# Rework of the start-up phase: row broadcast of f2 by DMA, split load of x, early packing of the first row block, reordered preparation and deviation steps

A Trainium2 kernel in raw Bass, reviewed for correctness before it was run.

## The reference

~~~python
import numpy as np
import jax
import jax.numpy as jnp
def _softmax(x, axis=-1):
    return jax.nn.softmax(x, axis=axis)
def _gelu(x):
    return jax.nn.gelu(x, approximate=True)
def _silu(x):
    return jax.nn.silu(x)
def _sigmoid(x):
    return jax.nn.sigmoid(x)
def _layernorm(x, axis=-1, eps=1e-5):
    m = jnp.mean(x, axis=axis, keepdims=True)
    v = jnp.var(x, axis=axis, keepdims=True)
    return (x - m) / jnp.sqrt(v + eps)
def _scatter_add(tgt, idx, src, axis=0):
    return tgt.at[idx].add(src)
def _segment_sum(src, seg, n):
    return jax.ops.segment_sum(src, seg, n)
kernel_name = 'mk_adj_resnorm_d2_adj_128_a2e952'
def setup_inputs(seed: int = 0):
    np.random.seed(seed)
    _w = jnp.asarray
    def _rec_inputs():
        import jax
        import jax.numpy as jnp
        _gk = jax.random.key(seed)
        x = -0.000929 + 1 * jax.random.normal(jax.random.fold_in(_gk, 1), (8192, 128), jnp.float32)
        _a = jax.random.bernoulli(jax.random.fold_in(_gk, 2), 0.000976562, (8192, 8192))
        _af = _a.astype(jnp.float32)
        adj = _af
        return x, adj
    x, adj = _rec_inputs()
    def _L0_gnn_setup():
        import jax, jax.numpy as jnp
        import numpy as np
        N, EMB, HID = (8192, 128, 128)
        key = jax.random.key(seed)
        k1, k2, k3, k4, k5, k6, k7, k8 = jax.random.split(key, 8)
        inlayer = jax.random.normal(k1, (N, EMB), dtype=jnp.float32)
        inlayer2 = jax.random.normal(k2, (N, 2 * EMB), dtype=jnp.float32)
        adj_mat = jax.random.randint(k3, (N, N), 0, 2).astype(jnp.float32)
        W1 = jax.random.normal(k4, (HID, 2 * EMB), dtype=jnp.float32) / np.sqrt(2 * EMB)
        w2 = jax.random.normal(k5, (HID,), dtype=jnp.float32) / np.sqrt(HID)
        b2 = jax.random.normal(k6, (), dtype=jnp.float32) * 0.01
        w3 = jax.random.normal(k7, (HID,), dtype=jnp.float32) / np.sqrt(HID)
        b3 = jax.random.normal(k8, (), dtype=jnp.float32) * 0.01
        return {'inlayer': inlayer, 'inlayer2': inlayer2, 'adj_mat': adj_mat, 'W1': W1, 'w2': w2, 'b2': b2, 'w3': w3, 'b3': b3}
    _L0_gnn_all = _L0_gnn_setup()
    _L0_gnn_in = {k: v for k, v in _L0_gnn_all.items() if k in ('inlayer2', 'W1', 'w2', 'b2', 'w3', 'b3', )}
    del _L0_gnn_all
    def _L1_gnn_setup():
        import jax, jax.numpy as jnp
        import numpy as np
        V0, V1, C = (64, 128, 128)
        V = V0 * V1
        key = jax.random.key(seed)
        ks = jax.random.split(key, 8)
        x = jax.random.normal(ks[0], (V, C), dtype=jnp.float32)
        edge_index = jax.random.randint(ks[1], (2, 100), 0, V)
        L = jnp.zeros((2, 2), dtype=jnp.float32)
        mass = jax.random.uniform(ks[2], (V,), dtype=jnp.float32) + 0.5
        evals0 = jax.random.uniform(ks[3], (V0,), dtype=jnp.float32) * 2.0
        evals1 = jax.random.uniform(ks[4], (V1,), dtype=jnp.float32) * 2.0
        evecs = jax.random.normal(ks[5], (V, V), dtype=jnp.float32) / np.float32(np.sqrt(V))
        diffusion_time = jax.random.uniform(ks[6], (2, C), dtype=jnp.float32)
        return {'x': x, 'edge_index': edge_index, 'L': L, 'mass': mass, 'evals0': evals0, 'evals1': evals1, 'evecs': evecs, 'diffusion_time': diffusion_time}
    _L1_gnn_all = _L1_gnn_setup()
    _L1_gnn_in = {k: v for k, v in _L1_gnn_all.items() if k in ('edge_index', 'L', 'mass', 'evals0', 'evals1', 'diffusion_time', )}
    del _L1_gnn_all
    return {
        "x": x,
        "adj": adj,
        "L0_gnn_inlayer2": _L0_gnn_in["inlayer2"],
        "L0_gnn_W1": _L0_gnn_in["W1"],
        "L0_gnn_w2": _L0_gnn_in["w2"],
        "L0_gnn_b2": _L0_gnn_in["b2"],
        "L0_gnn_w3": _L0_gnn_in["w3"],
        "L0_gnn_b3": _L0_gnn_in["b3"],
        "L1_gnn_edge_index": _L1_gnn_in["edge_index"],
        "L1_gnn_L": _L1_gnn_in["L"],
        "L1_gnn_mass": _L1_gnn_in["mass"],
        "L1_gnn_evals0": _L1_gnn_in["evals0"],
        "L1_gnn_evals1": _L1_gnn_in["evals1"],
        "L1_gnn_diffusion_time": _L1_gnn_in["diffusion_time"],
    }
def reference(x, adj, L0_gnn_inlayer2, L0_gnn_W1, L0_gnn_w2, L0_gnn_b2, L0_gnn_w3, L0_gnn_b3, L1_gnn_edge_index, L1_gnn_L, L1_gnn_mass, L1_gnn_evals0, L1_gnn_evals1, L1_gnn_diffusion_time):
    import jax
    import jax.numpy as jnp
    def _L0_gnn_ref(inlayer, inlayer2, adj_mat, W1, w2, b2, w3, b3):
        import jax, jax.numpy as jnp
        import numpy as np
        N, EMB, HID = (8192, 128, 128)
        in_fts = jnp.einsum('ne,he->nh', inlayer2, W1)
        f1 = in_fts @ w2 + b2
        f2 = in_fts @ w3 + b3
        logits = f1[:, None] + f2[None, :]
        logits = adj_mat * logits
        bias_mat = -1000000000.0 * (1.0 - (adj_mat > 0).astype(jnp.float32))
        coefs = jax.nn.softmax(jax.nn.leaky_relu(logits, 0.01) + bias_mat, axis=1)
        vals = coefs @ inlayer
        return vals
    def _L1_gnn_ref(x, edge_index, L, mass, evals0, evals1, evecs, diffusion_time):
        import jax, jax.numpy as jnp
        import numpy as np
        V0, V1, C = (64, 128, 128)
        V = V0 * V1
        x_spec = evecs.T @ (x * mass[:, None])
        e0 = jnp.exp(-evals0[:, None] * diffusion_time[0][None, :])
        e1 = jnp.exp(-evals1[:, None] * diffusion_time[1][None, :])
        diffusion_coefs = (e0[:, None, :] * e1[None, :, :]).reshape(V0 * V1, C)
        x_diffuse = evecs @ (diffusion_coefs * x_spec)
        return x_diffuse
    x = _layernorm(x + _L0_gnn_ref(x, L0_gnn_inlayer2, adj, L0_gnn_W1, L0_gnn_w2, L0_gnn_b2, L0_gnn_w3, L0_gnn_b3), axis=-1)
    x = _layernorm(x + _L1_gnn_ref(x, L1_gnn_edge_index, L1_gnn_L, L1_gnn_mass, L1_gnn_evals0, L1_gnn_evals1, adj, L1_gnn_diffusion_time), axis=-1)
    return x
_drawn_inputs = setup_inputs
def setup_inputs(seed=0):
    import zlib
    import numpy as np
    out = dict(_drawn_inputs(seed))
    spreads = {'L1_gnn_L': (0.0, 0.1)}
    factors = {}
    for name, (base, spread) in spreads.items():
        noise = np.random.default_rng([zlib.crc32(name.encode()), seed]).standard_normal(out[name].shape)
        drawn = base * np.exp(spread * noise) if base else spread * noise
        out[name] = jnp.asarray(drawn.astype(out[name].dtype))
    for name, factor in factors.items():
        out[name] = (out[name] * factor).astype(out[name].dtype)
    return out
~~~

## The kernel before

This version passed the check below.

Parts that the change does not touch are left out, as marked.

~~~python
import concourse.bass as bass
from concourse import mybir
from contextlib import ExitStack
P = 128
def build(nc, adj, x, in2T, W1, w32, b32, mass_t, evals0, evals1, dt_rows, out):
    fp32, bf16, fp16 = mybir.dt.float32, mybir.dt.bfloat16, mybir.dt.float16
    fp8, u8, u16 = mybir.dt.float8e4, mybir.dt.uint8, mybir.dt.uint16
    ALU, ACT, AX = mybir.AluOpType, mybir.ActivationFunctionType, mybir.AxisListType
    N, C = x.shape
    EMB2 = in2T.shape[0]
    KE = EMB2 // P
    T = N // P
    BT = 8
    BW = BT * P
    NB = T // BT
    FW = 512
    FC = N // FW
    NC = NB // 2
    LEAD = 3
    LB = 4
    HB = NB // 2
    Z = 2 * (C + 1)
    ZL = C + 1
    LO = 2.0 ** 11
    ZS = 2.0 ** 6
    YS = 2.0 ** 8
    GS = 2.0 ** -2
    EPS = 1e-5
    SLOPE = 0.01
    EDGE = 0x3F80
    EDGE8 = 1.875
    G = NB
    PI = 8
    NPC = T // PI
    RING = 4
    adjT8 = nc.dram_tensor("adjT8", (T, P, T * P), u8, kind="Internal").ap()
    adj8 = nc.dram_tensor("adj8", (T, P, T * P), u8, kind="Internal").ap()
    adj8_g = adj8.rearrange("t p (g j) -> g t p j", g=G)
    x1_d = nc.dram_tensor("x1_d", (T, P, C), fp32, kind="Internal").ap()
    f_d = nc.dram_tensor("f_d", (2, N), fp32, kind="Internal").ap()
# ... lines 41 to 44 left out
    with ctx:
        def sb(name, shape, dt):
            return ctx.enter_context(nc.sbuf_tensor(name, shape, dt))
        def sem(name):
            return ctx.enter_context(nc.semaphore(name))
# ... lines 50 to 100 left out
        dts = sb("dts", [P, 2, C], fp32)
        e1 = sb("e1", [P, C], fp32)
        xt = sb("xt", [P, 2, C], fp32)
        u = sb("u", [P, ZL], fp32)
# ... lines 105 to 111 left out
        bank = [ctx.enter_context(nc.psum_tensor(f"bank{k}", [P, 512], fp32)) for k in range(8)]
        tp = [bank[4 + k][:, :].bitcast(bf16) for k in range(4)]
        tp_u16 = [bank[4 + k][:, :].bitcast(u16) for k in range(4)]
        tp_hi8 = [bank[4 + k][:, :].bitcast(fp8).rearrange("p (j h) -> p j h", h=2)[:, :, 1] for k in range(4)]
        f_bank = [bank[k][0:2, :] for k in (0, 2, 3)]
        def acc(ib_par, m):
            return bank[2 * ib_par + m][:, 0:Z]
        weights_loaded, consts_loaded, x_loaded = map(sem, ("weights_loaded", "consts_loaded", "x_loaded"))
        in2_loaded = [sem(f"in2_loaded{k}") for k in range(NB)]
        ident_step, ones_ready = sem("ident_step"), sem("ones_ready")
        v_summed, v_ready, f_summed, f_rows_ready, top_step, top_spread, f_stored, fT_loaded, f_turned = map(
            sem, ("v_summed", "v_ready", "f_summed", "f_rows_ready", "top_step", "top_spread", "f_stored",
                  "fT_loaded", "f_turned"))
        f2_spread, spread_by_act, spread_by_dve = map(sem, ("f2_spread", "spread_by_act", "spread_by_dve"))
        mean_summed, mean_ready, dve_prep, act_prep = map(sem, ("mean_summed", "mean_ready", "dve_prep", "act_prep"))
        zt_ready = [sem(f"zt_ready{m}") for m in range(2)]
        zhi_ready, zlo_ready = sem("zhi_ready"), sem("zlo_ready")
        adj_loaded = [sem(f"adj_loaded{k}") for k in range(NC)]
        pack_ready = sem("pack_ready")
        pack_stored = [sem(f"pack_stored{k}") for k in range(2)]
        label_ready, transposed, labT_ready, aT_ready, masks_ready, multiplied = map(sem, (
            "label_ready", "transposed", "labT_ready", "aT_ready", "masks_ready", "multiplied"))
        aT_stored = [sem(f"aT_stored{k}") for k in range(2)]
        xt_loaded = [sem(f"xt_loaded{k}") for k in range(2)]
        x1_stored = [sem(f"x1_stored{k}") for k in range(2)]
        fin, sd_ready, y_step = sem("fin"), sem("sd_ready"), sem("y_step")
        piece_loaded = [sem(f"piece_loaded{k}") for k in range(RING)]
        piece_used = sem("piece_used")
        lo_ready, spec_step, e_arg_ready, e_ready, zh2_ready, z2_ready = map(sem, (
            "lo_ready", "spec_step", "e_arg_ready", "e_ready", "zh2_ready", "z2_ready"))
        slab_loaded = [sem(f"slab_loaded{k}") for k in range(RING)]
        rows_done, lo3_ready, fin3, sd3_ready = map(sem, ("rows_done", "lo3_ready", "fin3", "sd3_ready"))
        xr_loaded = [sem(f"xr_loaded{k}") for k in range(2)]
        out_stored = [sem(f"out_stored{k}") for k in range(2)]
        FIN = 13
        FIN3 = 6
        SPEC = 4
        YST = 3
        block = ctx.enter_context(nc.Block())
        def ab(t, shape):
            return t.to_broadcast(shape)
        waits_passed = {n: sem(f"waits_passed_{n}") for n in ("sp", "pool", "dve", "pe")}
        def passed(eng, name):
            eng.sem_inc(waits_passed[name], 1)
        @block.sync
        def _(sp):
            sp.dma_start(w1s[:, :], W1).then_inc(weights_loaded, 16)
            sp.dma_start(w32s[:, :], w32).then_inc(weights_loaded, 16)
            sp.dma_start(b32s[:, :], b32).then_inc(weights_loaded, 16)
            for s in range(NB):
                sp.dma_start(in2[:, :, s * BW:(s + 1) * BW],
                             in2T[:, s * BW:(s + 1) * BW].rearrange("(k p) n -> p k n", p=P)
                             ).then_inc(in2_loaded[s], 16)
            sp.dma_start(x_all, x.rearrange("(t p) c -> p t c", p=P)).then_inc(x_loaded, 16)
            def load_adj(ib, c):
                sp.dma_start(stage[:, 2 * c:2 * c + 2, :],
                             adj_t[ib, :, 2 * c * BW:(2 * c + 2) * BW].rearrange("p (b j) -> p b j", b=2)
                             ).then_inc(adj_loaded[c], 16)
            sp.wait_ge(f_rows_ready, FC)
            sp.dma_start(f_d, f_rows).then_inc(f_stored, 16)
            sp.wait_ge(f_stored, 16)
            sp.dma_start(fT, f_d.rearrange("r (t p) -> t r p", p=P)).then_inc(fT_loaded, 16)
            for c in range(NC):
                load_adj(0, c)
            def row_block(ib, last):
                for c in range(NC):
                    sp.wait_ge(label_ready, NB * ib + 2 * c + 2)
                    passed(sp, "sp")
                    sp.wait_ge(pack_ready, NC * ib + c + 1)
                    passed(sp, "sp")
                    if not last:
                        load_adj(ib + 1, c)
                    if c % 2 == 1:
                        sp.dma_start(adj8[ib, :, c // 2 * HB * BW:(c // 2 + 1) * HB * BW], packed[:, c // 2, :]
                                     ).then_inc(pack_stored[c // 2], 16)
            row_block(0, False)
            with sp.Fori(1, T - 1) as ib:
                row_block(ib, False)
            row_block(T - 1, True)
            sp.wait_ge(label_ready, NB * T)
            def load_piece(g, k, reuse):
                if reuse:
                    sp.wait_ge(piece_used, NPC * g + k - RING + 1)
                passed(sp, "sp")
                sp.dma_start(piece_b[:, k % RING],
                             adj8_g[g, k * PI:(k + 1) * PI].rearrange("t p j -> p t j")
                             ).then_inc(piece_loaded[k % RING], 16)
            for k in range(NPC):
                if k == NPC - 1:
                    for h in range(2):
                        sp.wait_ge(pack_stored[h], 16 * T)
                elif k == 0:
                    sp.wait_ge(pack_stored[0], 16 * (T - 1))
                load_piece(0, k, k >= RING)
            with sp.Fori(1, G) as g:
                for k in range(NPC):
                    load_piece(g, k, True)
# ... lines 209 to 245 left out
        def _(pool):
            pool.memset(ident[:, :], 0.0).then_inc(ident_step, 1)
            pool.memset(identf[:, :], 0.0).then_inc(ident_step, 1)
            pool.memset(inv_n[:, :], 1.0 / N).then_inc(ones_ready, 1)
            pool.memset(ones[:, :], 1.0).then_inc(ones_ready, 1)
            pool.memset(eps[:, :], EPS).then_inc(ones_ready, 1)
            pool.wait_ge(ident_step, 2)
            for m in (ident, identf):
                pool.affine_select(out=m[:, :], in_=m[:, :], compare_op=ALU.not_equal, fill=1.0,
                                   base=0, pattern=[[-1, P]], channel_multiplier=1).then_inc(ident_step, 1)
            pool.dma_start(mass[:, :], mass_t).then_inc(consts_loaded, 16)
            pool.dma_start(ev0[:, :], evals0.partition_broadcast(P)).then_inc(consts_loaded, 16)
            pool.dma_start(ev1[:, :], evals1).then_inc(consts_loaded, 16)
            pool.dma_start(dts[:, :, :], dt_rows.partition_broadcast(P)).then_inc(consts_loaded, 16)
            pool.wait_ge(x_loaded, 16)
            pool.wait_ge(dve_prep, 6)
            for h in range(NB):
                for m in range(2):
                    if h >= 1:
                        pool.wait_ge(zlo_ready, 2 * h + m - 1)
                    pool.tensor_tensor(zt[:, m], x_all[:, h * BT:(h + 1) * BT, :],
                                       wj[:, m, h * BT:(h + 1) * BT].unsqueeze(2).to_broadcast([P, BT, C]),
                                       ALU.mult).then_inc(zt_ready[m], 1)
            def load_xt(ib, par, first):
                if not first:
                    pool.wait_ge(fin, FIN * (ib - 2) + 9)
                pool.dma_start(xt[:, par, :], x_t[ib]).then_inc(xt_loaded[par], 16)
            def store_x1(ib, par):
                pool.wait_ge(fin, FIN * ib + FIN)
                passed(pool, "pool")
                pool.dma_start(x1_d[ib], x1[:, par, :]).then_inc(x1_stored[par], 16)
            def y_of(ib, par, first=False):
                if not first:
                    pool.wait_ge(y_step, YST * ib)
                pool.wait_ge(fin, FIN * ib + FIN)
                pool.tensor_tensor(ym[:, :], x1[:, par, :], ab(mass[:, bass.ds(ib, 1)], [P, C]), ALU.mult
                                   ).then_inc(y_step, 1)
                pool.wait_ge(y_step, YST * ib + 1)
                pool.tensor_copy(y[:, ib, 0:C], ym[:, :]
                                 ).then_inc(y_step, 1)
                pool.wait_ge(y_step, YST * ib + 2)
                pool.tensor_tensor(y[:, ib, C:2 * C], ym[:, :], y[:, ib, 0:C], ALU.subtract
                                   ).then_inc(y_step, 1)
            pool.wait_ge(zlo_ready, 2 * NB)
            def pack(ib, c, first):
                pool.wait_ge(adj_loaded[c], 16 * ib + 16)
                if c % 2 == 0 and not first:
                    pool.wait_ge(pack_stored[c // 2], 16 * ib)
                passed(pool, "pool")
                pool.affine_select(out=packed[:, c // 2, c % 2 * 2 * BW:(c % 2 + 1) * 2 * BW], in_=adj_b[:, c, :],
                                   compare_op=ALU.not_equal, fill=0, base=1, pattern=[[0, 2 * BW]],
                                   channel_multiplier=0).then_inc(pack_ready, 1)
            def row_block(ib, par, first=False):
                pack(ib, 0, False)
                pack(ib, 1, False)
                load_xt(ib, par, first)
                pack(ib, 2, False)
                pack(ib, 3, False)
                store_x1(ib - 1, 1 - par)
                if first:
                    pool.wait_ge(mean_ready, 1)
                y_of(ib - 1, 1 - par, first)
            for c in range(NC):
                pack(0, c, True)
            load_xt(0, 0, True)
            row_block(1, 1, True)
            with pool.Fori(1, T // 2) as q:
                for par in range(2):
                    row_block(2 * q + par, par)
            store_x1(T - 1, 1)
            y_of(T - 1, 1)
        @block.scalar
        def _(act):
            def spread(s):
                act.wait_ge(f2_spread, s + 1)
                act.wait_ge(f_stored, 16)
                act.activation(f2row[:, s * FW:(s + 1) * FW], bank[4 + s % 4][:, :], ACT.Copy
                               ).then_inc(spread_by_act, 1)
            for s in range(4):
                spread(s)
            act.wait_ge(dve_prep, 2)
            act.activation(wj[:, 0, :], f2s[:, :], ACT.Exp).then_inc(act_prep, 1)
            act.activation(wj[:, 1, :], f2s[:, :], ACT.Exp, scale=SLOPE).then_inc(act_prep, 1)
            act.wait_ge(dve_prep, 4)
            act.activation(row_pos[:, 0, :], tmp_a[:, :], ACT.Exp, scale=1.0 - SLOPE).then_inc(act_prep, 1)
            act.activation(row_neg[:, 0, :], tmp_b[:, :], ACT.Exp, scale=SLOPE - 1.0).then_inc(act_prep, 1)
            act.wait_ge(dve_prep, 7)
            act.activation(e1[:, :], e1[:, :], ACT.Exp, scale=-1.0).then_inc(act_prep, 1)
            for s in range(FC - 4, FC):
                spread(s)
            def split_high(h, m):
                act.wait_ge(zt_ready[m], h + 1)
                act.activation(z[:, h * BT:(h + 1) * BT, m, 0:C], zt[:, m], ACT.Copy, scale=1.0 / LO
                               ).then_inc(zhi_ready, 1)
            def bank_out(ib, b, first):
                n = NB * ib + b
                act.wait_ge(transposed, n + 1)
                if not (first and b < 2):
                    act.wait_ge(masks_ready, n - 1)
                if not first and b % HB == 0:
                    act.wait_ge(aT_stored[b // HB], 16 * ib)
                act.activation(labT[:, b % 2, :], tp_u16[b % 4], ACT.Copy).then_inc(labT_ready, 1)
                dst = aT_half[:, b // HB, (b % HB) * BW:(b % HB + 1) * BW].bitcast(fp8)
                act.activation(dst, tp_hi8[b % 4], ACT.Copy, scale=1.0 / EDGE8, saturate=False
                               ).then_inc(aT_ready, 1)
            def store_aT(ib, h):
                act.wait_ge(aT_ready, NB * ib + HB * (h + 1))
                act.dma_start(adjT8[ib, :, h * HB * BW:(h + 1) * HB * BW], aT_half[:, h, :]
                              ).then_inc(aT_stored[h], 16)
            def deviation(ib):
                act.wait_ge(fin, FIN * ib + 11)
                act.activation(sd[:, :], mv[:, 1:2], ACT.Sqrt, bias=eps[:, :]).then_inc(sd_ready, 1)
            def row_block(ib, first):
                for b in range(NB):
                    bank_out(ib, b, first)
                    if b == 0 and not first:
                        store_aT(ib - 1, 1)
                    if b == HB:
                        store_aT(ib, 0)
                    if b == NB - 1 and not first:
                        deviation(ib - 1)
            for h in range(NB):
                for m in range(2):
                    split_high(h, m)
                if h >= 1:
                    bank_out(0, h - 1, True)
                if h == HB + 1:
                    store_aT(0, 0)
            bank_out(0, NB - 1, True)
            act.wait_ge(ones_ready, 3)
            with act.Fori(1, T) as ib:
                row_block(ib, False)
            store_aT(T - 1, 1)
            deviation(T - 1)
            def group(g, par, first):
                act.wait_ge(piece_used, NPC * g + NPC)
                if not first:
                    act.wait_ge(spec_step, SPEC * g)
                for k in range(4):
                    act.activation(wide_f[0][:, 2 * k:2 * k + 2, :],
                                   bank[4 - 4 * par + k][:, :].rearrange("p (t c) -> p t c", t=2)[:, :, C:2 * C],
                                   ACT.Copy, scale=1.0 / (YS * EDGE8)).then_inc(lo_ready, 1)
                act.wait_ge(e_arg_ready, g + 1)
                act.activation(wide_f[1], wide_f[1], ACT.Exp, scale=-1.0).then_inc(e_ready, 1)
                act.wait_ge(spec_step, SPEC * g + 3)
                act.activation(z2[:, bass.ds(g * BT, BT), 0:C], wide_f[0], ACT.Copy, scale=GS
                               ).then_inc(zh2_ready, 1)
                act.wait_ge(spec_step, SPEC * g + 4)
                act.activation(z2[:, bass.ds(g * BT, BT), C:2 * C], wide_f[2], ACT.Copy, scale=LO
                               ).then_inc(z2_ready, 1)
            for par in range(2):
                group(par, par, par == 0)
            with act.Fori(1, G // 2) as q:
                for par in range(2):
                    group(2 * q + par, par, False)
            def finish(ib, k):
                act.wait_ge(rows_done, ib + 1)
                act.activation(u[:, 0:C], bank[4 + k][:, C:2 * C], ACT.Copy, scale=1.0 / (LO * GS)
                               ).then_inc(lo3_ready, 1)
                act.wait_ge(fin3, FIN3 * ib + 4)
                act.activation(sd[:, :], mv[:, 1:2], ACT.Sqrt, bias=eps[:, :]).then_inc(sd3_ready, 1)
            for k in range(RING):
                finish(k, k)
            with act.Fori(1, T // RING) as q:
                for k in range(RING):
                    finish(RING * q + k, k)
        @block.vector
        def _(dve):
            dve.wait_ge(v_summed, 1)
            dve.tensor_copy(v32[:, :, :], bank[1][:, 0:2 * KE].rearrange("p (k w) -> p k w", k=KE)
                            ).then_inc(v_ready, 1)
            dve.wait_ge(weights_loaded, 48)
            def chunk_top(s):
                dve.wait_ge(f_rows_ready, s + 1)
                dve.reduce_max(tops[:, s:s + 1], f_rows[0:1, s * FW:(s + 1) * FW], axis=AX.X).then_inc(top_step, 1)
            for s in range(FC):
                dve.wait_ge(f_summed, s + 1)
                dve.tensor_scalar(f_rows[:, s * FW:(s + 1) * FW], f_bank[s % 3], b32s[:, :], None, ALU.add
                                  ).then_inc(f_rows_ready, 1)
                if s >= 1:
                    chunk_top(s - 1)
            chunk_top(FC - 1)
            dve.wait_ge(top_step, FC)
            dve.reduce_max(top1[:, :], tops[:, :], axis=AX.X).then_inc(top_step, 1)
            dve.wait_ge(top_spread, 1)
            dve.tensor_copy(F2[:, :], bank[1][:, 2 * KE:2 * KE + 1]).then_inc(dve_prep, 1)
            dve.wait_ge(dve_prep, 1)
            dve.wait_ge(f_turned, 1)
            f2, f1 = bank[3][:, 0:T], bank[3][:, T:2 * T]
            dve.tensor_scalar(f2s[:, :], f2, F2[:, :], None, ALU.subtract).then_inc(dve_prep, 1)
            dve.tensor_scalar(tmp_a[:, :], f1, F2[:, :], 0.0, ALU.add, ALU.min).then_inc(dve_prep, 1)
            dve.tensor_scalar(tmp_b[:, :], f1, F2[:, :], 0.0, ALU.add, ALU.max).then_inc(dve_prep, 1)
            dve.tensor_scalar(nf1[:, :], f1, -1.0, None, ALU.mult).then_inc(dve_prep, 1)
            def spread(s):
                dve.wait_ge(f2_spread, s + 1)
                dve.tensor_copy(f2row[:, s * FW:(s + 1) * FW], bank[4 + s % 4][:, :]).then_inc(spread_by_dve, 1)
            for s in range(4, 8):
                spread(s)
            dve.wait_ge(act_prep, 2)
            dve.tensor_scalar(wj[:, :, :], wj[:, :, :], ZS * LO, None, ALU.mult).then_inc(dve_prep, 1)
            dve.wait_ge(consts_loaded, 64)
            dve.tensor_scalar(e1[:, :], dts[:, 1, :], ev1[:, :], None, ALU.mult).then_inc(dve_prep, 1)
            dve.tensor_scalar(mass[:, :], mass[:, :], YS, None, ALU.mult).then_inc(dve_prep, 1)
            dve.wait_ge(dve_prep, 6)
            for m in range(2):
                dve.tensor_scalar(z[:, :, m, C], wj[:, m, :], 1.0 / LO, None, ALU.mult).then_inc(dve_prep, 1)
            dve.wait_ge(dve_prep, 10)
            for m in range(2):
                dve.scalar_tensor_tensor(z[:, :, m, C + ZL], z[:, :, m, C], -LO, wj[:, m, :], ALU.mult, ALU.add
                                         ).then_inc(dve_prep, 1)
            for s in range(8, FC - 4):
                spread(s)
            dve.wait_ge(act_prep, 4)
            for r in (row_pos, row_neg):
                dve.tensor_scalar(r[:, 1, :], r[:, 0, :], 1.0 / (ZS * LO), None, ALU.mult).then_inc(dve_prep, 1)
            dve.wait_ge(dve_prep, 14)
            for r in (row_pos, row_neg):
                dve.tensor_scalar(r[:, 0, :], r[:, 0, :], 1.0 / ZS, None, ALU.mult).then_inc(dve_prep, 1)
            def table_low(h, m):
                dve.wait_ge(zhi_ready, 2 * h + m + 1)
                dve.scalar_tensor_tensor(z[:, h * BT:(h + 1) * BT, m, ZL:ZL + C],
                                         z[:, h * BT:(h + 1) * BT, m, 0:C], -LO, zt[:, m], ALU.mult, ALU.add
                                         ).then_inc(zlo_ready, 1)
            def make_label(ib, b, fresh):
                if b % 2 == 0:
                    dve.wait_ge(adj_loaded[b // 2], 16 * ib + 16)
                dve.scalar_tensor_tensor(label[:, b % LB, :], f2row[:, b * BW:(b + 1) * BW], nf1[:, bass.ds(ib, 1)],
                                         adj_hi[:, b, :], ALU.is_gt, ALU.add).then_inc(label_ready, 1)
            def masks(ib, b, fresh):
                n = NB * ib + b
                dve.wait_ge(labT_ready, n + 1)
                if not (fresh and b < 2):
                    dve.wait_ge(multiplied, n - 1)
                dve.tensor_scalar(m_pos[:, b % 2, :], labT[:, b % 2, :], float(EDGE + 1), None, ALU.is_equal)
                dve.tensor_scalar(m_neg[:, b % 2, :], labT[:, b % 2, :], float(EDGE), None, ALU.is_equal
                                  ).then_inc(masks_ready, 1)
            def finish(ib, par, step, reuse):
# ... lines 483 to 485 left out
                if step == 0:
                    dve.wait_ge(multiplied, NB * ib + NB)
                    dve.tensor_scalar(u[:, :], pos[:, 0:ZL], row_pos[:, 0, one], None, ALU.mult).then_inc(fin, 1)
                elif step == 1:
                    dve.wait_ge(fin, n + 1)
# ... lines 491 to 500 left out
                elif step == 4:
                    dve.wait_ge(fin, n + 4)
                    dve.tensor_scalar(col[:, 0:1], u[:, C:ZL], 0.0, None, ALU.is_le).then_inc(fin, 1)
                elif step == 5:
                    dve.wait_ge(fin, n + 5)
# ... lines 506 to 520 left out
                elif step == 10:
                    dve.wait_ge(fin, n + 10)
                    passed(dve, "dve")
                    dve.bn_aggr(mv[:, :], st[:, :]).then_inc(fin, 1)
                elif step == 11:
                    dve.wait_ge(sd_ready, ib + 1)
                    dve.reciprocal(col[:, 3:4], sd[:, :]).then_inc(fin, 1)
                else:
                    dve.wait_ge(fin, n + 12)
                    if reuse:
                        dve.wait_ge(x1_stored[par], 8 * (ib - par))
                        dve.wait_ge(y_step, YST * ib - 2 * YST + 1)
                    dve.tensor_scalar(x1[:, par, :], tt[:, :], mv[:, 0:1], col[:, 3:4], ALU.subtract, ALU.mult
                                      ).then_inc(fin, 1)
            AFTER_MASKS = ((), (0,), (2,), (4,), (6, 7), (9,), (), ())
            AFTER_LABEL = ((), (1,), (3,), (5,), (8,), (10,), (), (11, 12))
            def row_block(ib, par, last, reuse):
                for b in range(NB):
                    masks(ib, b, False)
                    for step in AFTER_MASKS[b]:
                        finish(ib - 1, 1 - par, step, reuse)
                    if b + LEAD < NB:
                        make_label(ib, b + LEAD, False)
                    elif not last:
                        make_label(ib + 1, b + LEAD - NB, False)
                    for step in AFTER_LABEL[b]:
                        finish(ib - 1, 1 - par, step, reuse)
            dve.wait_ge(spread_by_dve, FC - 8)
            dve.wait_ge(spread_by_act, 4)
            make_label(0, 0, True)
            for h in range(NB):
                table_low(h, 0)
                table_low(h, 1)
                if h + 1 < NB:
                    if h + 1 == 2:
                        dve.wait_ge(spread_by_act, 8)
                    make_label(0, h + 1, True)
                if h >= 1:
                    masks(0, h - 1, True)
            masks(0, NB - 1, True)
            make_label(1, 0, False)
            dve.wait_ge(mean_summed, 1)
            dve.tensor_copy(xmean[:, :], bank[2][:, 0:C]).then_inc(mean_ready, 1)
            for b in range(1, LEAD):
                make_label(1, b, False)
            row_block(1, 1, False, False)
            row_block(2, 0, False, False)
            row_block(3, 1, False, True)
            with dve.Fori(2, T // 2 - 1) as q:
                for par in range(2):
                    row_block(2 * q + par, par, False, True)
            row_block(T - 2, 0, False, True)
            row_block(T - 1, 1, True, True)
            for step in range(FIN):
                finish(T - 1, 1, step, True)
            def spectrum(g, par, first):
                n = SPEC * g
                if not first:
                    dve.wait_ge(z2_ready, g)
                dve.tensor_tensor(wide_f[1], dts[:, 0, :].unsqueeze(1).to_broadcast([P, BT, C]),
                                  ev0[:, bass.ds(g * BT, BT)].unsqueeze(2).to_broadcast([P, BT, C]), ALU.mult
                                  ).then_inc(e_arg_ready, 1)
                for k in range(4):
                    dve.wait_ge(lo_ready, 4 * g + k + 1)
                    last = dve.scalar_tensor_tensor(
# ... lines 586 to 588 left out
                        wide_f[0][:, 2 * k:2 * k + 2, :], ALU.mult, ALU.add)
                last.then_inc(spec_step, 1)
                dve.wait_ge(spec_step, n + 1)
                dve.tensor_tensor(wide_f[0], wide_f[0], e1[:, :].unsqueeze(1).to_broadcast([P, BT, C]), ALU.mult
                                  ).then_inc(spec_step, 1)
                dve.wait_ge(spec_step, n + 2)
                dve.wait_ge(e_ready, g + 1)
                dve.tensor_tensor(wide_f[0], wide_f[0], wide_f[1], ALU.mult).then_inc(spec_step, 1)
                dve.wait_ge(spec_step, n + 3)
                dve.wait_ge(zh2_ready, g + 1)
                dve.scalar_tensor_tensor(wide_f[2], wide_f[0], GS, z2[:, bass.ds(g * BT, BT), 0:C],
                                         ALU.mult, ALU.subtract).then_inc(spec_step, 1)
            dve.wait_ge(act_prep, 5)
            dve.wait_ge(pack_ready, NC * T)
            spectrum(0, 0, True)
            spectrum(1, 1, False)
# ... lines 605 to 638 left out
        def _(pe):
            pe.wait_ge(weights_loaded, 48)
            for k in range(KE):
                last = pe.matmul(bank[1][:, 2 * k:2 * k + 2], w1s[:, k * P:(k + 1) * P], w32s[:, :],
                                 start=True, stop=True)
            last.then_inc(v_summed, 1)
            pe.wait_ge(v_ready, 1)
            for s in range(FC):
                pe.wait_ge(in2_loaded[s * FW // BW], 16)
                if s >= 3:
                    pe.wait_ge(f_rows_ready, s - 2)
                for k in range(KE):
                    last = pe.matmul(f_bank[s % 3], v32[:, k, :], in2[:, k, s * FW:(s + 1) * FW],
                                     start=(k == 0), stop=(k == KE - 1))
                last.then_inc(f_summed, 1)
            pe.wait_ge(ident_step, 4)
            pe.wait_ge(ones_ready, 3)
            pe.wait_ge(top_step, FC + 1)
            pe.matmul(bank[1][:, 2 * KE:2 * KE + 1], ones[:, :], top1[:, :], start=True, stop=True
                      ).then_inc(top_spread, 1)
            def spread(s):
                if 4 <= s < 8:
                    pe.wait_ge(spread_by_act, s - 3)
                elif s >= 8:
                    pe.wait_ge(spread_by_dve, s - 7)
                pe.matmul(bank[4 + s % 4][:, :], ones[:, :], f_rows[0:1, s * FW:(s + 1) * FW],
                          start=True, stop=True).then_inc(f2_spread, 1)
            for s in range(4):
                spread(s)
            pe.wait_ge(fT_loaded, 16)
            for w in range(2):
                last = pe.matmul(bank[3][:, w * T:(w + 1) * T], fT[:, w, :], identf[0:T, 0:T], start=True, stop=True)
            last.then_inc(f_turned, 1)
            for s in range(4, FC):
                spread(s)
            def mean(ts):
                for t in ts:
                    last = pe.matmul(bank[2][:, 0:C], inv_n[:, :], x_all[:, t, :], start=(t == 0), stop=(t == T - 1))
                return last
            def transposes(ib, b, fresh):
                n = NB * ib + b
                pe.wait_ge(label_ready, n + 1)
                if not (fresh and b < 4):
                    pe.wait_ge(aT_ready, n - 3)
                for k in range(BT):
                    last = pe.transpose(tp[b % 4][:, k * P:(k + 1) * P], label_t[:, b % LB, k * P:(k + 1) * P],
                                        ident[:, :])
                last.then_inc(transposed, 1)
            def products(ib, b, par, fresh, reuse):
                n = NB * ib + b
                pe.wait_ge(masks_ready, n + 1)
                if fresh:
                    pe.wait_ge(zlo_ready, 2 * b + 2)
                if reuse and b == 0:
                    pe.wait_ge(fin, FIN * ib - 2 * FIN + 4)
                for k in range(BT):
                    t = b * BT + k
                    for m, mask in enumerate((m_pos, m_neg)):
                        last = pe.matmul(acc(par, m), mask[:, b % 2, k * P:(k + 1) * P], z[:, t, m, :],
                                         start=(t == 0), stop=(t == T - 1))
                last.then_inc(multiplied, 1)
            def row_block(ib, par, last, reuse):
                for b in range(NB):
                    if b + 2 < NB:
                        transposes(ib, b + 2, False)
                    elif not last:
                        transposes(ib + 1, b + 2 - NB, False)
                    products(ib, b, par, False, reuse)
            pe.wait_ge(spread_by_act, 8)
            pe.wait_ge(spread_by_dve, FC - 8)
            pe.wait_ge(x_loaded, 16)
            transposes(0, 0, True)
            transposes(0, 1, True)
            for b in range(NB):
                last = mean(range(b * BT, (b + 1) * BT))
                if b == NB - 1:
                    last.then_inc(mean_summed, 1)
                if b + 2 < NB:
                    transposes(0, b + 2, True)
                products(0, b, 0, True, False)
            transposes(1, 0, False)
            transposes(1, 1, False)
            row_block(1, 1, False, False)
            with pe.Fori(1, T // 2 - 1) as q:
                for par in range(2):
                    row_block(2 * q + par, par, False, True)
            row_block(T - 2, 0, False, True)
            row_block(T - 1, 1, True, True)
            def group(g, par, first):
                if first and par == 0:
                    pe.wait_ge(aT_ready, NB * T)
                    pe.wait_ge(y_step, YST * (T - 1))
                if first and par == 1:
                    pe.wait_ge(fin, FIN * T)
                if not first:
                    pe.wait_ge(spec_step, SPEC * g - 2 * SPEC + 1)
                for k in range(NPC):
# ... lines 736 to 739 left out
                    for r in range(PI):
                        it = k * PI + r
                        for jt in range(BT):
                            last = pe.matmul(bank[4 - 4 * par + jt // 2][:, (jt % 2) * 2 * C:(jt % 2 + 1) * 2 * C],
                                             piece[:, k % RING, r, jt * P:(jt + 1) * P], y[:, it, :],
                                             start=(it == 0 and jt % 2 == 0), stop=(it == T - 1),
                                             skip_group_check=True)
                    last.then_inc(piece_used, 1)
            group(0, 0, True)
            group(1, 1, True)
            with pe.Fori(1, G // 2) as q:
                for par in range(2):
                    group(2 * q + par, par, False)
            def sums(k, ts):
                for t in ts:
                    last = pe.matmul(bank[4 + k][:, 0:2 * C], slab[:, k, t * P:(t + 1) * P], z2[:, t, :],
# ... lines 756 to 772 left out
def kernel(**inputs):
# ... lines 774 to 793 left out
    for name, v in laid_out.items():
        v = np.ascontiguousarray(v)
        arrays[f"in_{name}"] = v
        args.append(nc.dram_tensor(f"in_{name}", v.shape, mb.dt.from_np(v.dtype), kind="ExternalInput").ap())
    out = nc.dram_tensor("out_0", a["x"].shape, mb.dt.float32, kind="ExternalOutput").ap()
# ... lines 799 to 802 left out
~~~

## The change

The change shortens the start of the kernel. The f2 row reaches all partitions through two broadcast DMAs from `f_d` into `f2row`, replacing sixteen ones-matmuls and their PSUM copies. The first two packs run inside the `zt` loop, with `aT_half[:, 1, :]` as a borrowed buffer. The `e1` and `mass` preparation moves ahead of the f rows, x arrives in two parts, and ScalarE's row loop is unrolled by two with `deviation` between row blocks.

~~~diff
--- before.py
+++ after.py
@@ -121,9 +121,9 @@
         ident_step, ones_ready = sem("ident_step"), sem("ones_ready")
         v_summed, v_ready, f_summed, f_rows_ready, top_step, top_spread, f_stored, fT_loaded, f_turned = map(
             sem, ("v_summed", "v_ready", "f_summed", "f_rows_ready", "top_step", "top_spread", "f_stored",
                   "fT_loaded", "f_turned"))
-        f2_spread, spread_by_act, spread_by_dve = map(sem, ("f2_spread", "spread_by_act", "spread_by_dve"))
+        f2row_loaded = [sem(f"f2row_loaded{k}") for k in range(2)]
         mean_summed, mean_ready, dve_prep, act_prep = map(sem, ("mean_summed", "mean_ready", "dve_prep", "act_prep"))
         zt_ready = [sem(f"zt_ready{m}") for m in range(2)]
         zhi_ready, zlo_ready = sem("zhi_ready"), sem("zlo_ready")
         adj_loaded = [sem(f"adj_loaded{k}") for k in range(NC)]
@@ -161,31 +161,40 @@
             for s in range(NB):
                 sp.dma_start(in2[:, :, s * BW:(s + 1) * BW],
                              in2T[:, s * BW:(s + 1) * BW].rearrange("(k p) n -> p k n", p=P)
                              ).then_inc(in2_loaded[s], 16)
-            sp.dma_start(x_all, x.rearrange("(t p) c -> p t c", p=P)).then_inc(x_loaded, 16)
+            XA = T * 3 // 4
+            def load_x(ts):
+                sp.dma_start(x_all[:, ts, :], x_t[ts].rearrange("t p c -> p t c")).then_inc(x_loaded, 16)
+            load_x(slice(0, XA))
             def load_adj(ib, c):
                 sp.dma_start(stage[:, 2 * c:2 * c + 2, :],
                              adj_t[ib, :, 2 * c * BW:(2 * c + 2) * BW].rearrange("p (b j) -> p b j", b=2)
                              ).then_inc(adj_loaded[c], 16)
             sp.wait_ge(f_rows_ready, FC)
             sp.dma_start(f_d, f_rows).then_inc(f_stored, 16)
+            load_x(slice(XA, T))
             sp.wait_ge(f_stored, 16)
             sp.dma_start(fT, f_d.rearrange("r (t p) -> t r p", p=P)).then_inc(fT_loaded, 16)
-            for c in range(NC):
-                load_adj(0, c)
-            def row_block(ib, last):
+            for k in range(2):
+                sp.dma_start(f2row[:, k * HB * BW:(k + 1) * HB * BW],
+                             f_d[0, k * HB * BW:(k + 1) * HB * BW].partition_broadcast(P)
+                             ).then_inc(f2row_loaded[k], 16)
+                for c in range(k * NC // 2, (k + 1) * NC // 2):
+                    load_adj(0, c)
+            def row_block(ib, last, first=False):
                 for c in range(NC):
                     sp.wait_ge(label_ready, NB * ib + 2 * c + 2)
                     passed(sp, "sp")
                     sp.wait_ge(pack_ready, NC * ib + c + 1)
                     passed(sp, "sp")
                     if not last:
                         load_adj(ib + 1, c)
                     if c % 2 == 1:
-                        sp.dma_start(adj8[ib, :, c // 2 * HB * BW:(c // 2 + 1) * HB * BW], packed[:, c // 2, :]
+                        sp.dma_start(adj8[ib, :, c // 2 * HB * BW:(c // 2 + 1) * HB * BW],
+                                     aT_half[:, 1, :] if first and c == 1 else packed[:, c // 2, :]
                                      ).then_inc(pack_stored[c // 2], 16)
-            row_block(0, False)
+            row_block(0, False, True)
             with sp.Fori(1, T - 1) as ib:
                 row_block(ib, False)
             row_block(T - 1, True)
             sp.wait_ge(label_ready, NB * T)
@@ -256,17 +265,28 @@
             pool.dma_start(mass[:, :], mass_t).then_inc(consts_loaded, 16)
             pool.dma_start(ev0[:, :], evals0.partition_broadcast(P)).then_inc(consts_loaded, 16)
             pool.dma_start(ev1[:, :], evals1).then_inc(consts_loaded, 16)
             pool.dma_start(dts[:, :, :], dt_rows.partition_broadcast(P)).then_inc(consts_loaded, 16)
-            pool.wait_ge(x_loaded, 16)
-            pool.wait_ge(dve_prep, 6)
+            def pack(ib, c, first):
+                pool.wait_ge(adj_loaded[c], 16 * ib + 16)
+                if c % 2 == 0 and not first:
+                    pool.wait_ge(pack_stored[c // 2], 16 * ib)
+                passed(pool, "pool")
+                half = aT_half[:, 1, :] if first and c < NC // 2 else packed[:, c // 2, :]
+                pool.affine_select(out=half[:, c % 2 * 2 * BW:(c % 2 + 1) * 2 * BW], in_=adj_b[:, c, :],
+                                   compare_op=ALU.not_equal, fill=0, base=1, pattern=[[0, 2 * BW]],
+                                   channel_multiplier=0).then_inc(pack_ready, 1)
+            pool.wait_ge(x_loaded, 32)
+            pool.wait_ge(dve_prep, 8)
             for h in range(NB):
                 for m in range(2):
                     if h >= 1:
                         pool.wait_ge(zlo_ready, 2 * h + m - 1)
                     pool.tensor_tensor(zt[:, m], x_all[:, h * BT:(h + 1) * BT, :],
                                        wj[:, m, h * BT:(h + 1) * BT].unsqueeze(2).to_broadcast([P, BT, C]),
                                        ALU.mult).then_inc(zt_ready[m], 1)
+                if 1 <= h < 3:
+                    pack(0, h - 1, True)
             def load_xt(ib, par, first):
                 if not first:
                     pool.wait_ge(fin, FIN * (ib - 2) + 9)
                 pool.dma_start(xt[:, par, :], x_t[ib]).then_inc(xt_loaded[par], 16)
@@ -286,16 +306,8 @@
                 pool.wait_ge(y_step, YST * ib + 2)
                 pool.tensor_tensor(y[:, ib, C:2 * C], ym[:, :], y[:, ib, 0:C], ALU.subtract
                                    ).then_inc(y_step, 1)
             pool.wait_ge(zlo_ready, 2 * NB)
-            def pack(ib, c, first):
-                pool.wait_ge(adj_loaded[c], 16 * ib + 16)
-                if c % 2 == 0 and not first:
-                    pool.wait_ge(pack_stored[c // 2], 16 * ib)
-                passed(pool, "pool")
-                pool.affine_select(out=packed[:, c // 2, c % 2 * 2 * BW:(c % 2 + 1) * 2 * BW], in_=adj_b[:, c, :],
-                                   compare_op=ALU.not_equal, fill=0, base=1, pattern=[[0, 2 * BW]],
-                                   channel_multiplier=0).then_inc(pack_ready, 1)
             def row_block(ib, par, first=False):
                 pack(ib, 0, False)
                 pack(ib, 1, False)
                 load_xt(ib, par, first)
@@ -304,9 +316,9 @@
                 store_x1(ib - 1, 1 - par)
                 if first:
                     pool.wait_ge(mean_ready, 1)
                 y_of(ib - 1, 1 - par, first)
-            for c in range(NC):
+            for c in range(NC // 2, NC):
                 pack(0, c, True)
             load_xt(0, 0, True)
             row_block(1, 1, True)
             with pool.Fori(1, T // 2) as q:
@@ -315,25 +327,16 @@
             store_x1(T - 1, 1)
             y_of(T - 1, 1)
         @block.scalar
         def _(act):
-            def spread(s):
-                act.wait_ge(f2_spread, s + 1)
-                act.wait_ge(f_stored, 16)
-                act.activation(f2row[:, s * FW:(s + 1) * FW], bank[4 + s % 4][:, :], ACT.Copy
-                               ).then_inc(spread_by_act, 1)
-            for s in range(4):
-                spread(s)
-            act.wait_ge(dve_prep, 2)
+            act.wait_ge(dve_prep, 1)
+            act.activation(e1[:, :], e1[:, :], ACT.Exp, scale=-1.0).then_inc(act_prep, 1)
+            act.wait_ge(dve_prep, 4)
             act.activation(wj[:, 0, :], f2s[:, :], ACT.Exp).then_inc(act_prep, 1)
             act.activation(wj[:, 1, :], f2s[:, :], ACT.Exp, scale=SLOPE).then_inc(act_prep, 1)
-            act.wait_ge(dve_prep, 4)
+            act.wait_ge(dve_prep, 6)
             act.activation(row_pos[:, 0, :], tmp_a[:, :], ACT.Exp, scale=1.0 - SLOPE).then_inc(act_prep, 1)
             act.activation(row_neg[:, 0, :], tmp_b[:, :], ACT.Exp, scale=SLOPE - 1.0).then_inc(act_prep, 1)
-            act.wait_ge(dve_prep, 7)
-            act.activation(e1[:, :], e1[:, :], ACT.Exp, scale=-1.0).then_inc(act_prep, 1)
-            for s in range(FC - 4, FC):
-                spread(s)
             def split_high(h, m):
                 act.wait_ge(zt_ready[m], h + 1)
                 act.activation(z[:, h * BT:(h + 1) * BT, m, 0:C], zt[:, m], ACT.Copy, scale=1.0 / LO
                                ).then_inc(zhi_ready, 1)
@@ -341,8 +344,10 @@
                 n = NB * ib + b
                 act.wait_ge(transposed, n + 1)
                 if not (first and b < 2):
                     act.wait_ge(masks_ready, n - 1)
+                if first and b == HB:
+                    act.wait_ge(pack_stored[0], 16)
                 if not first and b % HB == 0:
                     act.wait_ge(aT_stored[b // HB], 16 * ib)
                 act.activation(labT[:, b % 2, :], tp_u16[b % 4], ACT.Copy).then_inc(labT_ready, 1)
                 dst = aT_half[:, b // HB, (b % HB) * BW:(b % HB + 1) * BW].bitcast(fp8)
@@ -361,10 +366,8 @@
                     if b == 0 and not first:
                         store_aT(ib - 1, 1)
                     if b == HB:
                         store_aT(ib, 0)
-                    if b == NB - 1 and not first:
-                        deviation(ib - 1)
             for h in range(NB):
                 for m in range(2):
                     split_high(h, m)
                 if h >= 1:
@@ -372,11 +375,15 @@
                 if h == HB + 1:
                     store_aT(0, 0)
             bank_out(0, NB - 1, True)
             act.wait_ge(ones_ready, 3)
-            with act.Fori(1, T) as ib:
-                row_block(ib, False)
+            row_block(1, False)
+            with act.Fori(1, T // 2) as q:
+                for par in range(2):
+                    deviation(2 * q + par - 2)
+                    row_block(2 * q + par, False)
             store_aT(T - 1, 1)
+            deviation(T - 2)
             deviation(T - 1)
             def group(g, par, first):
                 act.wait_ge(piece_used, NPC * g + NPC)
                 if not first:
@@ -414,8 +421,11 @@
             dve.wait_ge(v_summed, 1)
             dve.tensor_copy(v32[:, :, :], bank[1][:, 0:2 * KE].rearrange("p (k w) -> p k w", k=KE)
                             ).then_inc(v_ready, 1)
             dve.wait_ge(weights_loaded, 48)
+            dve.wait_ge(consts_loaded, 64)
+            dve.tensor_scalar(e1[:, :], dts[:, 1, :], ev1[:, :], None, ALU.mult).then_inc(dve_prep, 1)
+            dve.tensor_scalar(mass[:, :], mass[:, :], YS, None, ALU.mult).then_inc(dve_prep, 1)
             def chunk_top(s):
                 dve.wait_ge(f_rows_ready, s + 1)
                 dve.reduce_max(tops[:, s:s + 1], f_rows[0:1, s * FW:(s + 1) * FW], axis=AX.X).then_inc(top_step, 1)
             for s in range(FC):
@@ -428,35 +438,25 @@
             dve.wait_ge(top_step, FC)
             dve.reduce_max(top1[:, :], tops[:, :], axis=AX.X).then_inc(top_step, 1)
             dve.wait_ge(top_spread, 1)
             dve.tensor_copy(F2[:, :], bank[1][:, 2 * KE:2 * KE + 1]).then_inc(dve_prep, 1)
-            dve.wait_ge(dve_prep, 1)
+            dve.wait_ge(dve_prep, 3)
             dve.wait_ge(f_turned, 1)
             f2, f1 = bank[3][:, 0:T], bank[3][:, T:2 * T]
             dve.tensor_scalar(f2s[:, :], f2, F2[:, :], None, ALU.subtract).then_inc(dve_prep, 1)
             dve.tensor_scalar(tmp_a[:, :], f1, F2[:, :], 0.0, ALU.add, ALU.min).then_inc(dve_prep, 1)
             dve.tensor_scalar(tmp_b[:, :], f1, F2[:, :], 0.0, ALU.add, ALU.max).then_inc(dve_prep, 1)
             dve.tensor_scalar(nf1[:, :], f1, -1.0, None, ALU.mult).then_inc(dve_prep, 1)
-            def spread(s):
-                dve.wait_ge(f2_spread, s + 1)
-                dve.tensor_copy(f2row[:, s * FW:(s + 1) * FW], bank[4 + s % 4][:, :]).then_inc(spread_by_dve, 1)
-            for s in range(4, 8):
-                spread(s)
-            dve.wait_ge(act_prep, 2)
+            dve.wait_ge(act_prep, 3)
             dve.tensor_scalar(wj[:, :, :], wj[:, :, :], ZS * LO, None, ALU.mult).then_inc(dve_prep, 1)
-            dve.wait_ge(consts_loaded, 64)
-            dve.tensor_scalar(e1[:, :], dts[:, 1, :], ev1[:, :], None, ALU.mult).then_inc(dve_prep, 1)
-            dve.tensor_scalar(mass[:, :], mass[:, :], YS, None, ALU.mult).then_inc(dve_prep, 1)
-            dve.wait_ge(dve_prep, 6)
+            dve.wait_ge(dve_prep, 8)
             for m in range(2):
                 dve.tensor_scalar(z[:, :, m, C], wj[:, m, :], 1.0 / LO, None, ALU.mult).then_inc(dve_prep, 1)
             dve.wait_ge(dve_prep, 10)
             for m in range(2):
                 dve.scalar_tensor_tensor(z[:, :, m, C + ZL], z[:, :, m, C], -LO, wj[:, m, :], ALU.mult, ALU.add
                                          ).then_inc(dve_prep, 1)
-            for s in range(8, FC - 4):
-                spread(s)
-            dve.wait_ge(act_prep, 4)
+            dve.wait_ge(act_prep, 5)
             for r in (row_pos, row_neg):
                 dve.tensor_scalar(r[:, 1, :], r[:, 0, :], 1.0 / (ZS * LO), None, ALU.mult).then_inc(dve_prep, 1)
             dve.wait_ge(dve_prep, 14)
             for r in (row_pos, row_neg):
@@ -544,17 +544,16 @@
                     elif not last:
                         make_label(ib + 1, b + LEAD - NB, False)
                     for step in AFTER_LABEL[b]:
                         finish(ib - 1, 1 - par, step, reuse)
-            dve.wait_ge(spread_by_dve, FC - 8)
-            dve.wait_ge(spread_by_act, 4)
+            dve.wait_ge(f2row_loaded[0], 16)
             make_label(0, 0, True)
             for h in range(NB):
                 table_low(h, 0)
                 table_low(h, 1)
                 if h + 1 < NB:
-                    if h + 1 == 2:
-                        dve.wait_ge(spread_by_act, 8)
+                    if h + 1 == HB:
+                        dve.wait_ge(f2row_loaded[1], 16)
                     make_label(0, h + 1, True)
                 if h >= 1:
                     masks(0, h - 1, True)
             masks(0, NB - 1, True)
@@ -655,23 +654,12 @@
             pe.wait_ge(ones_ready, 3)
             pe.wait_ge(top_step, FC + 1)
             pe.matmul(bank[1][:, 2 * KE:2 * KE + 1], ones[:, :], top1[:, :], start=True, stop=True
                       ).then_inc(top_spread, 1)
-            def spread(s):
-                if 4 <= s < 8:
-                    pe.wait_ge(spread_by_act, s - 3)
-                elif s >= 8:
-                    pe.wait_ge(spread_by_dve, s - 7)
-                pe.matmul(bank[4 + s % 4][:, :], ones[:, :], f_rows[0:1, s * FW:(s + 1) * FW],
-                          start=True, stop=True).then_inc(f2_spread, 1)
-            for s in range(4):
-                spread(s)
             pe.wait_ge(fT_loaded, 16)
             for w in range(2):
                 last = pe.matmul(bank[3][:, w * T:(w + 1) * T], fT[:, w, :], identf[0:T, 0:T], start=True, stop=True)
             last.then_inc(f_turned, 1)
-            for s in range(4, FC):
-                spread(s)
             def mean(ts):
                 for t in ts:
                     last = pe.matmul(bank[2][:, 0:C], inv_n[:, :], x_all[:, t, :], start=(t == 0), stop=(t == T - 1))
                 return last
@@ -703,11 +691,9 @@
                         transposes(ib, b + 2, False)
                     elif not last:
                         transposes(ib + 1, b + 2 - NB, False)
                     products(ib, b, par, False, reuse)
-            pe.wait_ge(spread_by_act, 8)
-            pe.wait_ge(spread_by_dve, FC - 8)
-            pe.wait_ge(x_loaded, 16)
+            pe.wait_ge(x_loaded, 32)
             transposes(0, 0, True)
             transposes(0, 1, True)
             for b in range(NB):
                 last = mean(range(b * BT, (b + 1) * BT))
~~~

## The check

The check is the build for the chip, then a run in the instruction-level simulator with its race detector on. The run must end, and the outputs must be finite and agree with the reference within bounds. The ways it can end:

A. it passes
B. a data race: two accesses to the same memory (SBUF, PSUM or DRAM) that nothing orders, a PSUM bank conflict among them
C. a semaphore race: a wait that different increments can meet, or an increment or clear that is not ordered with a wait and can change what the wait sees
D. deadlock or hang: instructions wait on each other for ever, whether the build finds the cycle, the simulator stops, or the run times out
E. NaN or inf turns up in an output or on the way
F. wrong values: finite, but they differ from the reference by more than the check allows
G. a read of memory that was never written or still holds another tile's data, or an access out of bounds
H. the build refuses the kernel: no space, an operand or instruction that the hardware rules do not allow, or a check of the builder such as low-precision accumulation
I. the chip stops the program with an error

## The review, before the run

**f2row and f_rows (least trust).** The declarations are left out, but three things say that `f_rows` is a view of `f2row`.
- It is passed bare in `sp.dma_start(f_d, f_rows)`, as views are here, while owned buffers are indexed.
- The old ScalarE `spread` waited `act.wait_ge(f_stored, 16)` before writing `f2row`. That wait only makes sense if the write destroys what the store to `f_d` reads.
- A separate [2, 8192] fp32 buffer costs 32 KiB per partition. By their indices stage, z, x_all/y, f2row, labels, masks, packed and aT_half already come to roughly 200 KiB. The Trainium skill's SBUF page gives about 208 KiB usable.

In the old code every write of `f2row` followed `f2_spread`. TensorE gave that only after `pe.wait_ge(top_step, FC + 1)`, so every `chunk_top` read was finished.

Now SP writes `f2row` after only `f_rows_ready >= 16` and `f_stored >= 16`. On VectorE the sixteenth `f_rows_ready` comes from `tensor_scalar` of chunk 15. `chunk_top(14)` and `chunk_top(15)` are issued after it and read `f_rows[0:1, 7168:8192]`. The broadcast with k=1 writes columns 4096 to 8191 of all partitions, partition 0 included.

SP waits on neither `top_step` nor anything derived from it; `f_stored` counts the store's own read. The two reads are unordered against this DMA. In time the store and the queue probably let the reductions finish first, so values would survive, but a detector that follows orderings should report it. The k=0 half is safe: its last reader, `chunk_top(7)`, precedes `tensor_scalar` of chunk 15 on VectorE.

**f_d to f2row otherwise.** The read of `f_d` follows `f_stored`. Row 0 is f2, the same row `fT[:, 0]` supplies. Shapes are [128, 4096] on both sides, and fp32 on both if the view holds, so no cast on an SP DMA. Labels 0–3 wait for `f2row_loaded[0]`, labels 4–7 for `f2row_loaded[1]`. Safe.

**dve_prep and act_prep.** The new `dve_prep` order is e1 1, mass 2, F2 3, f2s 4, tmp_a 5, tmp_b 6, nf1 7, wj 8, then 10, 12, 14, 16. ScalarE waits 1, 4, 6; Pool waits 8; all match. `act_prep` is e1 1, wj 2–3, row_pos/row_neg 4–5, against waits 3 and 5. Safe.

**Early consts wait.** VectorE waits `consts_loaded` 64 before the f rows. Pool issues those DMAs without waiting on VectorE. No cycle.

**x_loaded.** Two DMAs give 32, and both readers wait for 32. Slices 0:48 and 48:64 cover T=64.

**Borrowed aT_half[:, 1].** Pool writes both quarters (`pack_ready` 1 and 2). SP stores after `pack_ready >= 2`. ScalarE first overwrites this half at `bank_out(0, 4)` after `act.wait_ge(pack_stored[0], 16)`. Label 3 is made at h=2, pack 1 at h=2, and the wait comes at h=5, so there is no cycle. The next store on `pack_stored[0]` needs label 12, which needs ScalarE's row block 1, so that wait is unambiguous. `packed` is first written after `zlo_ready` 16, as before.

**deviation.** `row_block(1)`, then deviations 0 to 61 before row blocks 2 to 63, then 62 and 63. Each runs once, in the old position relative to `bank_out(ib, 7)`. `sd_ready` counts agree.

**PSUM.** Banks 4–7 have no start-up user before the transposes. Banks 1–3 are protected by `top_step`, label waits and mask waits. Safe.

**Numerics.** The broadcast copies fp32 exactly and later formulas are unchanged.

Chances: A 0.28, B 0.60, C 0.03, D 0.03, E 0.01, F 0.02, G 0.01, H 0.02, I 0.00.

Forecast: B

## The result

The version failed with a data race.

~~~text
RaceCondition: Single-core race (core 0)
WRITE(f2_region) without proper synchronization with prior op READ(f2_region) which is DVE instruction #34, but this WRITE is only synchronized with DVE instructions through #33. The current op is SDMA packets on HWDGE queue of SP (qSPDynamicHW) engines 0,1,2,3,4,5,6,7,8,9,10,11,12,13,14,15 (#17 on engine 0).
Prior Instruction I-1189 : DVE TensorReduce wait:S[f_rows_ready]>=15 out=[dt.float32@tops_set+14:[[16, 1], [1, 1]]] in=[dt.float32@f2_region_set+7168:[[8192, 1], [1, 512]]] op=AluOpType.max axis=AxisListType.X  update:S[top_step]++1
Current Instruction I-72 :  SP DMACopy out=[dt.float32@f2_region_set+4096:[[8192, 128], [1, 4096]]] in=[dt.float32@f_d_set+4096:[[0, 128], [1, 4096]]] queue=qSPDynamicHW mode=Copy oob_is_err=True cce_op=AluOpType.bypass single_packet=False ant_dge_precooked=True  update:S[f2row_loaded1]+=16
~~~

## The repair

A later version passed the same check. Against the failing version:

~~~diff
--- before.py
+++ after.py
@@ -169,18 +169,19 @@
             def load_adj(ib, c):
                 sp.dma_start(stage[:, 2 * c:2 * c + 2, :],
                              adj_t[ib, :, 2 * c * BW:(2 * c + 2) * BW].rearrange("p (b j) -> p b j", b=2)
                              ).then_inc(adj_loaded[c], 16)
             sp.wait_ge(f_rows_ready, FC)
             sp.dma_start(f_d, f_rows).then_inc(f_stored, 16)
             load_x(slice(XA, T))
             sp.wait_ge(f_stored, 16)
             sp.dma_start(fT, f_d.rearrange("r (t p) -> t r p", p=P)).then_inc(fT_loaded, 16)
+            sp.wait_ge(top_step, FC)
             for k in range(2):
                 sp.dma_start(f2row[:, k * HB * BW:(k + 1) * HB * BW],
                              f_d[0, k * HB * BW:(k + 1) * HB * BW].partition_broadcast(P)
                              ).then_inc(f2row_loaded[k], 16)
                 for c in range(k * NC // 2, (k + 1) * NC // 2):
                     load_adj(0, c)
             def row_block(ib, last, first=False):
                 for c in range(NC):
                     sp.wait_ge(label_ready, NB * ib + 2 * c + 2)
~~~

## Why

`f_rows` and `f2row` share one buffer. The tool names it `f2_region` in both instructions: the reduction reads it at offset 7168, and the DMA writes it from offset 4096 over 128 partitions. The declarations are left out, but the message settles the sharing.

The reader is `chunk_top(14)`, that is `dve.reduce_max(tops[:, s:s + 1], f_rows[0:1, s * FW:(s + 1) * FW], axis=AX.X)`. With `FW` = 512 it starts at column 14 × 512 = 7168, writes `tops` column 14 and waits for `f_rows_ready` >= 15. All three figures match the printed reduction.

The writer is the broadcast into `f2row[:, k * HB * BW:(k + 1) * HB * BW]` with k = 1. `HB * BW` is 4 × 1024, so it writes columns 4096 to 8191 of every partition, partition 0 included.

On SP the DMA follows `sp.wait_ge(f_rows_ready, FC)` and `sp.wait_ge(f_stored, 16)`. The first is met by the `tensor_scalar` of chunk 15. The second reports only SP's own store.

VectorE's instructions, waits left aside, are: v32 copy 1, `e1` 2, `mass` 3, `tensor_scalar` of chunk 0 4. After that come pairs, with chunk s at 2s + 3 and `chunk_top(s - 1)` one later. Chunk 15 is #33 and `chunk_top(14)` is #34. This fits "only synchronized with DVE instructions through #33".

`chunk_top(15)`, #35, reads columns 7680 to 8191 and lacks an order in the same way. The one report printed does not name it.

The version before was ordered by a route that the change deleted. Every write of `f2row` waited on `f2_spread`. TensorE raised that only after `pe.wait_ge(top_step, FC + 1)`, when all sixteen reductions were complete. With the matmul route went that edge, and no wait on SP ahead of the broadcasts replaced it.

The repair is one line, `sp.wait_ge(top_step, FC)`, ahead of both broadcasts. Each `chunk_top` adds 1 to `top_step`. The only other increment, on `top1`, comes after `dve.wait_ge(top_step, FC)`. The value 16 therefore means that all sixteen reductions have finished.

This is a cure: it orders the accesses and hides nothing. It adds no cycle, because the two reductions issued after chunk 15's `tensor_scalar`, which SP already awaits, wait on nothing but `f_rows_ready`. It stands after the `fT` load, which is not held back.

By VectorE's order the k = 0 half did not need the wait. Its last reader, `chunk_top(7)`, is #20, and the report names only the k = 1 DMA. A version with the wait in front of the second DMA alone was not run. No other line differs, so the rest of the change passes as it stands.

## On a chip

By the code, an overlap would probably leave the result unchanged: the DMA writes partition 0 from `f_d[0]`, a finished copy of the same row 0 of `f_rows` that the reductions read, so old and new bytes are equal. The missing order is real, but with equal bytes the code shows no way for it to change the maximum; no chip run is shown.

## The review in hindsight

The forecast was right, and so was the cause. The deciding step was to infer that `f_rows` is a view of `f2row`, in part from the old `act.wait_ge(f_stored, 16)` before a write of `f2row`, although the declarations are left out. The review then saw that `f_rows_ready` >= 16 comes from chunk 15's `tensor_scalar`, with `chunk_top(14)` and `chunk_top(15)` issued after it. It named the k = 1 half and cleared k = 0, which agrees with the report.

One step was weaker than the code allows: "In time the store and the queue probably let the reductions finish first, so values would survive". That rests survival on timing. The code gives a firmer ground: partition 0 receives the same f2 row that it already holds, so the maximum would probably be the same even under overlap.

## What to carry to other kernels

When a change replaces one producer of a buffer with another, list the waits the old producer inherited through other engines and check that the new one has each. Here a matmul's wait on `top_step` had also protected reads of a shared region. A wait on a semaphore says nothing of instructions issued after the one that raised it, so look for readers issued just after that increment. Identical bytes do not satisfy a race detector.
